# A change to a kernel

A Trainium2 kernel in Tile for eight cores. Each change is traced through the code before it is run; then its result is given, and at the end why.

## The reference

~~~python
import numpy as np
import jax
import jax.numpy as jnp
def _softmax(x, axis=-1):
    return jax.nn.softmax(x, axis=axis)
def _gelu(x):
    return jax.nn.gelu(x, approximate=True)
def _silu(x):
    return jax.nn.silu(x)
def _sigmoid(x):
    return jax.nn.sigmoid(x)
def _layernorm(x, axis=-1, eps=1e-05):
    m = jnp.mean(x, axis=axis, keepdims=True)
    v = jnp.var(x, axis=axis, keepdims=True)
    return (x - m) / jnp.sqrt(v + eps)
def _scatter_add(tgt, idx, src, axis=0):
    return tgt.at[idx].add(src)
def _segment_sum(src, seg, n):
    return jax.ops.segment_sum(src, seg, n)
kernel_name = 'mk_prb_d1_jaxref_r8_3d9be5'
def setup_float32(seed: int=0):
    np.random.seed(seed)
    _w = jnp.asarray
    def _L0_attn_setup():
        import jax, jax.numpy as jnp
        import numpy as np
        HEADS = 16
        key = jax.random.key(0)
        k1, k2, k3, k4 = jax.random.split(key, 4)
        C, T, E = (8, 512, 128)
        D = E // HEADS
        x = jax.random.normal(k1, (C, T, E), dtype=jnp.float32)
        Wq = jax.random.normal(k2, (D, D), dtype=jnp.float32) * (1.0 / np.sqrt(D))
        Wk = jax.random.normal(k3, (D, D), dtype=jnp.float32) * (1.0 / np.sqrt(D))
        Wv = jax.random.normal(k4, (D, D), dtype=jnp.float32) * (1.0 / np.sqrt(D))
        return {'x': x, 'Wq': Wq, 'Wk': Wk, 'Wv': Wv}
    _L0_attn_in = _L0_attn_setup()
    def _L0_ffn_setup():
        import jax, jax.numpy as jnp
        import numpy as np
        DIM = 128
        INTER = 176
        N_EXPERTS = 16
        TOPK = 2
        N_SHARED = 2
        SHARED_INTER = N_SHARED * INTER
        ROUTE_SCALE = 1.0
        key = jax.random.key(0)
        ks = jax.random.split(key, 16)
        s = 0.02
        return {'x': jax.random.normal(ks[0], (2, 256, DIM), dtype=jnp.float32), 'gate_w': jax.random.normal(ks[1], (DIM, N_EXPERTS), dtype=jnp.float32) * s, 'gate_b': jnp.zeros((N_EXPERTS,), dtype=jnp.float32), 'w1': jax.random.normal(ks[2], (N_EXPERTS, DIM, INTER), dtype=jnp.float32) * s, 'b1': jnp.zeros((N_EXPERTS, INTER), dtype=jnp.float32), 'w3': jax.random.normal(ks[3], (N_EXPERTS, DIM, INTER), dtype=jnp.float32) * s, 'b3': jnp.zeros((N_EXPERTS, INTER), dtype=jnp.float32), 'w2': jax.random.normal(ks[4], (N_EXPERTS, INTER, DIM), dtype=jnp.float32) * s, 'b2': jnp.zeros((N_EXPERTS, DIM), dtype=jnp.float32), 'sw1': jax.random.normal(ks[5], (DIM, SHARED_INTER), dtype=jnp.float32) * s, 'sb1': jax.random.normal(ks[6], (SHARED_INTER,), dtype=jnp.float32) * s, 'sw3': jax.random.normal(ks[7], (DIM, SHARED_INTER), dtype=jnp.float32) * s, 'sb3': jax.random.normal(ks[8], (SHARED_INTER,), dtype=jnp.float32) * s, 'sw2': jax.random.normal(ks[9], (SHARED_INTER, DIM), dtype=jnp.float32) * s, 'sb2': jax.random.normal(ks[10], (DIM,), dtype=jnp.float32) * s}
    _L0_ffn_in = _L0_ffn_setup()
    _d = {'L0_attn_x': _L0_attn_in['x'], 'L0_attn_Wq': _L0_attn_in['Wq'], 'L0_attn_Wk': _L0_attn_in['Wk'], 'L0_attn_Wv': _L0_attn_in['Wv'], 'L0_ffn_gate_w': _L0_ffn_in['gate_w'], 'L0_ffn_gate_b': _L0_ffn_in['gate_b'], 'L0_ffn_w1': _L0_ffn_in['w1'], 'L0_ffn_b1': _L0_ffn_in['b1'], 'L0_ffn_w3': _L0_ffn_in['w3'], 'L0_ffn_b3': _L0_ffn_in['b3'], 'L0_ffn_w2': _L0_ffn_in['w2'], 'L0_ffn_b2': _L0_ffn_in['b2'], 'L0_ffn_sw1': _L0_ffn_in['sw1'], 'L0_ffn_sb1': _L0_ffn_in['sb1'], 'L0_ffn_sw3': _L0_ffn_in['sw3'], 'L0_ffn_sb3': _L0_ffn_in['sb3'], 'L0_ffn_sw2': _L0_ffn_in['sw2'], 'L0_ffn_sb2': _L0_ffn_in['sb2']}
    _x0 = _d['L0_attn_x']
    _d['L0_attn_x'] = jax.random.normal(jax.random.fold_in(jax.random.key(0), 1), (16, 256, 128), dtype=_x0.dtype)
    del _x0
    return _d
def reference_float32(L0_attn_x, L0_attn_Wq, L0_attn_Wk, L0_attn_Wv, L0_ffn_gate_w, L0_ffn_gate_b, L0_ffn_w1, L0_ffn_b1, L0_ffn_w3, L0_ffn_b3, L0_ffn_w2, L0_ffn_b2, L0_ffn_sw1, L0_ffn_sb1, L0_ffn_sw3, L0_ffn_sb3, L0_ffn_sw2, L0_ffn_sb2):
    def _L0_attn_ref(x, Wq, Wk, Wv):
        import jax, jax.numpy as jnp
        import numpy as np
        HEADS = 16
        C, T, E = x.shape
        H = HEADS
        D = E // H
        xr = x.reshape(C, T, H, D)
        q = jnp.einsum('cthd,ed->cthe', xr, Wq)
        k = jnp.einsum('cthd,ed->cthe', xr, Wk)
        v = jnp.einsum('cthd,ed->cthe', xr, Wv)
        diag_scores = jnp.einsum('cthd,cthd->cth', q, k) / jnp.sqrt(jnp.asarray(E, x.dtype))
        probs = jax.nn.softmax(diag_scores, axis=0)
        vsum = v.sum(axis=1)
        attn = probs[..., None] * vsum[:, None, :, :]
        return attn.reshape(C, T, E)
    def _L0_ffn_ref(x, gate_w, gate_b, w1, b1, w3, b3, w2, b2, sw1, sb1, sw3, sb3, sw2, sb2):
        import jax, jax.numpy as jnp
        import numpy as np
        DIM = 128
        INTER = 176
        N_EXPERTS = 16
        TOPK = 2
        N_SHARED = 2
        SHARED_INTER = N_SHARED * INTER
        ROUTE_SCALE = 1.0
        shape = x.shape
        xf = x.reshape(-1, DIM)
        logits = xf @ gate_w + gate_b
        scores = jax.nn.softmax(logits.astype(jnp.float32), axis=-1)
        top_vals, top_idx = jax.lax.top_k(scores, TOPK)
        weights = (top_vals * ROUTE_SCALE).astype(x.dtype)
        cw = (jax.nn.one_hot(top_idx, N_EXPERTS, dtype=x.dtype) * weights[..., None]).sum(axis=1)
        h = jnp.einsum('td,edh->teh', xf, w1) + b1
        g = jnp.einsum('td,edh->teh', xf, w3) + b3
        a = jax.nn.silu(h) * g
        y = jnp.einsum('teh,ehd,te->td', a, w2, cw) + cw @ b2
        z = jax.nn.silu(xf @ sw1 + sb1) * (xf @ sw3 + sb3) @ sw2 + sb2
        return (y + z).reshape(shape)
    x = L0_attn_x
    xn = _layernorm(x, axis=-1)
    x = x + _L0_attn_ref(xn, L0_attn_Wq, L0_attn_Wk, L0_attn_Wv) + _L0_ffn_ref(xn, L0_ffn_gate_w, L0_ffn_gate_b, L0_ffn_w1, L0_ffn_b1, L0_ffn_w3, L0_ffn_b3, L0_ffn_w2, L0_ffn_b2, L0_ffn_sw1, L0_ffn_sb1, L0_ffn_sw3, L0_ffn_sb3, L0_ffn_sw2, L0_ffn_sb2)
    return x
_drawn_inputs = setup_float32
def setup_float32(seed=0):
    import zlib
    import numpy as np
    out = dict(_drawn_inputs(seed))
    spreads = {'L0_ffn_gate_b': (0.0, 0.8),
     'L0_ffn_b1': (0.0, 0.8),
     'L0_ffn_b3': (0.0, 0.8),
     'L0_ffn_b2': (0.0, 0.8)}
    factors = {'L0_ffn_gate_w': 7.468,
     'L0_ffn_w1': 8.0,
     'L0_ffn_w3': 8.0,
     'L0_ffn_w2': 8.0,
     'L0_ffn_sw1': 8.0,
     'L0_ffn_sb1': 8.0,
     'L0_ffn_sw3': 8.0,
     'L0_ffn_sb3': 8.0,
     'L0_ffn_sw2': 8.0,
     'L0_ffn_sb2': 18.143}
    for name, (base, spread) in spreads.items():
        noise = np.random.default_rng([zlib.crc32(name.encode()), seed]).standard_normal(out[name].shape)
        drawn = base * np.exp(spread * noise) if base else spread * noise
        out[name] = jnp.asarray(drawn.astype(out[name].dtype))
    for name, factor in factors.items():
        out[name] = (out[name] * factor).astype(out[name].dtype)
    return out
def setup_inputs():
    return {k: jnp.asarray(v).astype(jnp.bfloat16) for k, v in setup_float32(0).items()}
def reference(**inputs):
    out = reference_float32(**{k: v.astype(jnp.float32) for k, v in inputs.items()})
    return jax.tree.map(lambda v: v.astype(jnp.bfloat16), out)
~~~

## The kernel

This version passes the check below.

~~~python
from contextlib import ExitStack
import numpy as np
import ml_dtypes
import concourse.bass as bass
import concourse.tile as tile
from concourse import mybir
from concourse.replica_groups import (
    PhysicalAddress,
    get_dma_mask_from_physical,
    logical_to_physical_core_id,
)
BF = mybir.dt.bfloat16
F32 = mybir.dt.float32
ALU = mybir.AluOpType
ACTF = mybir.ActivationFunctionType
AX = mybir.AxisListType
GROUPS = [list(range(8))]
NG, NJ = 2, 11
SHW = [112, 112, 128]
N_SH = 3
N_T = N_SH + NG * NJ
VIA_ACT = {4, 7, 9, 12, 14, 17, 19, 22}
ON_DVE = {1, 3, 5, 8, 10, 13, 15, 18, 20, 21}
def input_shard_spec():
    return {"L0_attn_x": (None, ("core_a", "core_b", "hbm"), None)}
def _consts():
    p = np.arange(128)
    c16 = (p[:, None] // 8 == np.arange(16)[None, :]).astype(np.float64)
    a = np.concatenate([np.eye(128), c16], axis=1)
    hs = np.zeros((128, 4, 4, 16))
    he = np.zeros((128, 4, 128))
    for q in range(4):
        hs[:, q, q, :] = c16
        he[16 * q:16 * q + 16, q, :] = c16.T
    r16 = np.zeros((128, 128))
    r16[:16] = c16.T
    i8 = np.zeros((128, 128))
    i8[:8] = np.tile(np.eye(8), (1, 16))
    e8 = np.zeros((128, 2, 128))
    for g in range(2):
        e8[np.arange(128) // 16 + 8 * g, g, np.arange(128)] = 1.0
    c = np.concatenate([r16, i8, e8.reshape(128, 256)], axis=1)[:16]
    b = np.concatenate([hs.reshape(128, 256), he.reshape(128, 512)], axis=1)
    return [m.astype(ml_dtypes.bfloat16) for m in (a, b, c)]
def kernel(tc, ins, outs):
    nc = tc.nc
    V, S, G, T = nc.vector, nc.scalar, nc.gpsimd, nc.tensor
    out = outs[0][:, :, :]
    ins = {k.removeprefix("L0_"): v[(slice(None),) * len(v.shape)] for k, v in ins.items()}
    ca_np, cb_np, cs_np = _consts()
    ca_d = nc.inline_tensor(ca_np, name="ca_const")
    cb_d = nc.inline_tensor(cb_np, name="cb_const")
    cs_d = nc.inline_tensor(cs_np, name="cs_const")
    x = ins["attn_x"]
    with (
        tc.sbuf_pool(name="w", bufs=1) as wp,
        tc.sbuf_pool(name="s", bufs=4) as sp,
        tc.sbuf_pool(name="a0", bufs=8) as a0p,
        tc.sbuf_pool(name="a", bufs=8) as ap_,
        tc.psum_pool(name="pm", bufs=2) as pm,
        tc.psum_pool(name="ph", bufs=2) as ph,
        tc.psum_pool(name="pg", bufs=3) as pg,
        tc.psum_pool(name="py", bufs=1) as py,
        ExitStack() as stack,
    ):
        sched = ExitStack()
        sched.enter_context(tc.manual_schedule())
        def sb(shape, dt, name):
            return wp.tile(shape, dt, name=name)
        x_sb = sb([128, 4, 128], BF, "x_sb")
        ca = sb([128, 144], BF, "ca")
        gw = sb([128, 16], BF, "gw")
        gb = sb([128, 16], BF, "gb")
        sw1 = sb([128, 352], BF, "sw1")
        sw3 = sb([128, 352], BF, "sw3")
        sbr = sb([128, 6], BF, "sbr")
        w1 = [sb([128, 8, 176], BF, f"w1_{g}") for g in range(NG)]
        w3 = [sb([128, 8, 176], BF, f"w3_{g}") for g in range(NG)]
        w2 = [sb([128, NJ, 128], BF, f"w2_{g}") for g in range(NG)]
        cb = sb([128, 768], BF, "cb")
        cs16 = sb([16, 512], BF, "cs16")
        wqkv = sb([8, 3, 128], BF, "wqkv")
        br = sb([128, 2, NG, NJ], BF, "br")
        sw2 = sb([128, 3, 128], BF, "sw2")
        b2 = sb([16, 128], BF, "b2")
        cwT = sb([16, 512], BF, "cwT")
        ident = ca[:, 0:128]
        c16 = ca[:, 128:144]
        hs = cb[:, 0:256].rearrange("p (q m) -> p q m", q=4)
        he = cb[0:64, 256:768]
        r16 = cs16[:, 0:128]
        i8 = cs16[0:8, 128:256]
        e8 = cs16[:, 256:512].rearrange("e (g p) -> e g p", g=2)
        SY = nc.sync
        def windows(v, row):
            return bass.AP(v.tensor, v.offset, [[row, 128], [112 * row, 3], [1, row]])
        def load_w13(g):
            SY.dma_start(out=w1[g][:], in_=ins["ffn_w1"][8 * g:8 * g + 8].rearrange("e d h -> d e h"))
            SY.dma_start(out=w3[g][:], in_=ins["ffn_w3"][8 * g:8 * g + 8].rearrange("e d h -> d e h"))
        def load_w2(g):
            SY.dma_start(out=w2[g][:].rearrange("p j d -> p (j d)"),
                         in_=ins["ffn_w2"][8 * g:8 * g + 8].rearrange("e h d -> (e h d)").rearrange("(p f) -> p f", p=128))
        SY.dma_start(out=x_sb[:].rearrange("p q d -> p (q d)"), in_=x.rearrange("c (t q) d -> (c t) (q d)", q=4))
        S.dma_start(out=ca[:], in_=ca_d[:, :])
        S.dma_start(out=gw[:], in_=ins["ffn_gate_w"])
        S.dma_start(out=gb[:], in_=ins["ffn_gate_b"][None, :].to_broadcast([128, 16]))
        SY.dma_start(out=sw1[:], in_=ins["ffn_sw1"])
        SY.dma_start(out=sw3[:], in_=ins["ffn_sw3"])
        load_w13(0)
        SY.dma_start(out=cs16[:], in_=cs_d[:, :])
        SY.dma_start(out=sw2[:], in_=windows(ins["ffn_sw2"], 128))
        SY.dma_start(out=sw2[112:113, 0, :], in_=ins["ffn_sb2"][None, :])
        load_w2(0)
        SY.dma_start(out=cb[:], in_=cb_d[:, :])
        load_w13(1)
        load_w2(1)
        for k, nm in enumerate(("ffn_sb1", "ffn_sb3")):
            G.dma_start(out=sbr[:, 3 * k:3 * k + 3], in_=windows(ins[nm], 1).rearrange("p j o -> p (j o)"), allow_slow_non_contiguous=True)
        for k, nm in enumerate(("ffn_b1", "ffn_b3")):
            G.dma_start(out=br[:, k, :, :], in_=ins[nm].flatten().rearrange("(g p j) -> p g j", g=NG, j=NJ))
        for k, nm in enumerate(("attn_Wq", "attn_Wk", "attn_Wv")):
            G.dma_start(out=wqkv[:, k, :].rearrange("e (h d) -> e h d", h=16), in_=ins[nm][:, None, :].to_broadcast([8, 16, 8]))
        G.dma_start(out=b2[:], in_=ins["ffn_b2"])
        rstd = sb([128, 4], F32, "rstd")
        mv = sb([128, 4, 2], F32, "mv")
        eps = sb([128, 1], F32, "eps")
        ones = sb([128, 512], BF, "ones")
        V.memset(ones[:], 1.0)
        V.memset(eps[:], 1e-5)
        warm = sb([128, 1], F32, "warm")
        S.activation(out=warm[:], in_=eps[:], func=ACTF.Sqrt)
        dummy = pm.tile([128, 512], F32, name="dummy", tag="pm")
        def keep_warm(n, width=512):
            for _ in range(n):
                T.matmul(out=dummy[:, 0:width], lhsT=ones[:, 0:128], rhs=ones[:, 0:width], start=True, stop=True)
        st = sb([128, 4, 6], F32, "st")
        xn = sb([128, 4, 128], BF, "xn")
        xT = sb([128, 512], BF, "xT")
        cs = sb([128, 16], F32, "cs")
        lg = sb([128, 4, 16], F32, "lg")
        xnT = sb([128, 512], BF, "xnT")
        bc = lambda a: a.to_broadcast([128, 4, 16])
        keep_warm(5)
        for q in range(4):
            V.bn_stats(out=st[:, q, :], in_=x_sb[:, q, :])
        for q in range(4):
            V.bn_aggr(out=mv[:, q, :], in_=st[:, q, :])
        pxT = ph.tile([128, 512], BF, name="pxT", tag="h")
        for q in range(4):
            T.transpose(out=pxT[:, 128 * q:128 * q + 128], in_=x_sb[:, q, :], identity=ident)
        plg = pg.tile([128, 5, 16], F32, name="plg", tag="g")
        T.matmul(out=plg[:, 4, :], lhsT=ones[:, 0:128], rhs=gw[:], start=True, stop=True)
        keep_warm(2)
        S.activation(out=rstd[:], in_=mv[:, :, 1], func=ACTF.Sqrt, bias=eps[:], scale=1.0)
        S.copy(out=xT[:], in_=pxT[:])
        S.activation(out=warm[:], in_=eps[:], func=ACTF.Silu)
        V.tensor_copy(out=cs[:], in_=plg[:, 4, :])
        V.tensor_tensor(out=lg[:], in0=bc(cs[:, None, :]), in1=bc(mv[:, :, 0:1]), op=ALU.mult)
        V.reciprocal(out=rstd[:], in_=rstd[:])
        G.tensor_scalar(out=xn[:, 3, :], in0=x_sb[:, 3, :], scalar1=mv[:, 3, 0:1], scalar2=rstd[:, 3:4], op0=ALU.subtract, op1=ALU.mult)
        for q in range(3):
            V.tensor_scalar(out=xn[:, q, :], in0=x_sb[:, q, :], scalar1=mv[:, q, 0:1], scalar2=rstd[:, q:q + 1], op0=ALU.subtract, op1=ALU.mult)
        for q in range(4):
            T.matmul(out=plg[:, q, :], lhsT=xT[:, 128 * q:128 * q + 128], rhs=gw[:], start=True, stop=True)
        keep_warm(1)
        pxn = ph.tile([128, 512], BF, name="pxn", tag="h")
        for q in range(4):
            T.transpose(out=pxn[:, 128 * q:128 * q + 128], in_=xn[:, q, :], identity=ident)
        V.tensor_copy(out=xnT[:, 0:256], in_=pxn[:, 0:256])
        V.tensor_copy(out=xnT[:, 256:512], in_=pxn[:, 256:512])
        V.tensor_tensor(out=lg[:], in0=plg[:, 0:4, :], in1=lg[:], op=ALU.subtract)
        V.tensor_tensor(out=lg[:], in0=lg[:], in1=bc(rstd[:, :, None]), op=ALU.mult)
        V.tensor_tensor(out=lg[:], in0=lg[:], in1=bc(gb[:, None, :]), op=ALU.add)
        yacc = py.tile([128, 4, 128], F32, name="yacc")
        yflat = yacc[:].rearrange("p q d -> p (q d)")
        T.matmul(out=yflat, lhsT=ident, rhs=x_sb[:].rearrange("p q d -> p (q d)"), start=True, stop=False, skip_group_check=True)
        sbr32 = sb([128, 6], F32, "sbr32")
        br32 = sb([128, 2, NG, NJ], F32, "br32")
        G.tensor_copy(out=sbr32[:], in_=sbr[:])
        G.tensor_copy(out=br32[:], in_=br[:])
        gath = sb([128, 8, 512], BF, "gath")
        G.memset(gath[:].rearrange("p r f -> p (r f)").bitcast(F32), 0.0)
        tiles = {}
        w1f = [w[:].rearrange("d e h -> d (e h)").rearrange("d (p j) -> d p j", j=NJ) for w in w1]
        w3f = [w[:].rearrange("d e h -> d (e h)").rearrange("d (p j) -> d p j", j=NJ) for w in w3]
        cwB = [sb([128, 512], BF, f"cwB{g}") for g in range(NG)]
        def wts(i):
            if i < N_SH:
                m = SHW[i]
                return sw1[:, 112 * i:112 * i + m], sw3[:, 112 * i:112 * i + m], sbr32[0:m, i:i + 1], sbr32[0:m, 3 + i:4 + i], m
            g, j = divmod(i - N_SH, NJ)
            return w1f[g][:, :, j], w3f[g][:, :, j], br32[:, 0, g, j:j + 1], br32[:, 1, g, j:j + 1], 128
        def pe_hg(i):
            l1, l3, _, _, m = wts(i)
            h = ph.tile([128, 512], F32, name="h", tag="h")
            g = pg.tile([128, 512], F32, name="g", tag="g")
            T.matmul(out=h[0:m, :], lhsT=l1, rhs=xnT[:], start=True, stop=True)
            T.matmul(out=g[0:m, :], lhsT=l3, rhs=xnT[:], start=True, stop=True)
            tiles[i] = dict(h=h, g=g, m=m)
        def act_part(i):
            t = tiles[i]
            _, _, b1, b3, m = wts(i)
            t["s"] = s = sp.tile([128, 512], BF, name="s", tag="s")
            S.activation(out=s[0:m, :], in_=t["h"][0:m, :], func=ACTF.Silu, bias=b1, scale=1.0)
            if i in VIA_ACT:
                t["gs"] = gs = sp.tile([128, 512], BF, name="gs", tag="gs")
                S.activation(out=gs[:], in_=t["g"][:], func=ACTF.Identity, bias=b3, scale=1.0)
        def dve_part(i):
            t = tiles[i]
            _, _, b1, b3, m = wts(i)
            t["a0"] = a0 = a0p.tile([128, 512], BF, name="a0", tag="a0")
            if i == 0:
                V.memset(a0[96:128, :], 1.0)
            if i in VIA_ACT:
                V.tensor_tensor(out=a0[:], in0=t["gs"][:], in1=t["s"][:], op=ALU.mult)
            else:
                V.scalar_tensor_tensor(out=a0[0:m, :], in0=t["g"][0:m, :], scalar=b3, in1=t["s"][0:m, :], op0=ALU.add, op1=ALU.mult)
            if i < N_SH:
                t["a"] = a0
        def weigh(i):
            t = tiles[i]
            g, j = divmod(i - N_SH, NJ)
            t["a"] = a = ap_.tile([128, 512], BF, name="a", tag="a")
            eng = V if (i - N_SH) in ON_DVE else G
            eng.tensor_tensor(out=a[:], in0=t["a0"][:], in1=cwB[g][:], op=ALU.mult)
        def pe_y(i, last=False):
            a = tiles[i]["a"]
            if i < N_SH:
                k = (113, 112, 128)[i]
                rhs = sw2[0:k, i, :]
            else:
                g, j = divmod(i - N_SH, NJ)
                k, rhs = 128, w2[g][:, j, :]
            for q in range(4):
                T.matmul(out=yacc[:, q, :], lhsT=a[0:k, 128 * q:128 * q + 128], rhs=rhs, start=False, stop=last, skip_group_check=True)
        pe_hg(0)
        act_part(0)
        m8 = sb([128, 4, 8], F32, "m8")
        for q in range(4):
            V.max(out=m8[:, q, :], in_=lg[:, q, :])
        zz = sb([128, 4, 16], F32, "zz")
        msk = sb([128, 4, 16], F32, "msk")
        th = sb([128, 4, 16], F32, "th")
        dn = sb([128, 4, 16], F32, "dn")
        zs = sb([128, 4], F32, "zs")
        cw = sb([128, 4, 16], BF, "cw")
        V.tensor_tensor(out=zz[:], in0=lg[:], in1=bc(m8[:, :, 0:1]), op=ALU.subtract)
        S.activation(out=th[:], in_=zz[:], func=ACTF.Tanh, scale=0.5)
        V.tensor_tensor(out=msk[:], in0=lg[:], in1=bc(m8[:, :, 1:2]), op=ALU.is_ge)
        pe_hg(1)
        act_part(1)
        V.tensor_scalar(out=dn[:], in0=th[:], scalar1=-1.0, scalar2=1.0, op0=ALU.mult, op1=ALU.add)
        V.reciprocal(out=dn[:], in_=dn[:])
        V.scalar_tensor_tensor(out=zz[:], in0=th[:], scalar=1.0, in1=dn[:], op0=ALU.add, op1=ALU.mult)
        V.tensor_reduce(out=zs[:], in_=zz[:], axis=AX.X, op=ALU.add)
        V.tensor_tensor(out=msk[:], in0=msk[:], in1=zz[:], op=ALU.mult)
        V.reciprocal(out=zs[:], in_=zs[:])
        V.tensor_tensor(out=cw[:], in0=msk[:], in1=bc(zs[:, :, None]), op=ALU.mult)
        dve_part(0)
        pe_hg(2)
        act_part(2)
        pcw = pm.tile([16, 512], BF, name="pcw", tag="pm")
        for q in range(4):
            T.transpose(out=pcw[:, 128 * q:128 * q + 128], in_=cw[:, q, :], identity=ident)
        S.copy(out=cwT[:], in_=pcw[:])
        for g in range(NG):
            pcb = pm.tile([128, 512], F32, name="pcb", tag="pm")
            T.matmul(out=pcb[:], lhsT=e8[:, g, :], rhs=cwT[:], start=True, stop=True)
            S.copy(out=cwB[g][:], in_=pcb[:])
            if g == 0:
                pe_hg(3)
                act_part(3)
        dve_part(1)
        dve_part(2)
        bdv = sb([128, 128], BF, "bdv")
        bdm = sb([128, 128], BF, "bdm")
        mask3 = c16[:, :, None].to_broadcast([128, 16, 8])
        h16 = lambda a: a.rearrange("p (h e) -> p h e", h=16)
        xsT = sb([128, 16], BF, "xsT")
        mine = sb([16, 128], BF, "mine")
        every = sb([16, 8, 128], BF, "every")
        vsb = sb([128, 128], BF, "vsb")
        prod = sb([128, 512], BF, "prod")
        amx = sb([64, 8], F32, "amx")
        asm = sb([64, 8], F32, "asm")
        sc = sb([64, 128], F32, "sc")
        ath = sb([64, 128], F32, "ath")
        adn = sb([64, 128], F32, "adn")
        pT = sb([64, 128], BF, "pT")
        att = sb([128, 4, 128], BF, "att")
        tcv = lambda a: a.rearrange("p (c t) -> p t c", c=16)
        ctv = lambda a: a.rearrange("p (c t) -> p c t", c=16)
        b64 = lambda a: a[:, None, :].to_broadcast([64, 16, 8])
        hold = {}
        def v1():
            p = pm.tile([128, 2, 128], F32, name="pbd", tag="pm")
            T.matmul(out=p[:, 0, :], lhsT=wqkv[:, 2, :], rhs=i8, start=True, stop=True)
            T.matmul(out=p[:, 1, :], lhsT=wqkv[:, 0, :], rhs=wqkv[:, 1, :], start=True, stop=True)
            q_ = pm.tile([128, 16], F32, name="pxs", tag="pm")
            for q in range(4):
                T.matmul(out=q_[:], lhsT=xn[:, q, :], rhs=c16, start=q == 0, stop=q == 3)
            V.tensor_tensor(out=h16(bdv[:]), in0=h16(p[:, 0, :]), in1=mask3, op=ALU.mult)
            V.tensor_tensor(out=h16(bdm[:]), in0=h16(p[:, 1, :]), in1=mask3, op=ALU.mult)
            S.copy(out=xsT[:], in_=q_[:])
        def v2():
            p = pm.tile([16, 128], F32, name="pvs", tag="pm")
            T.matmul(out=p[:], lhsT=xsT[:], rhs=bdv[:], start=True, stop=True)
            S.copy(out=mine[:], in_=p[:])
        def v3():
            cc.remote_dma_broadcast_einops(every[:], mine[:], remote_sem=vrecv, repeat="R p f -> S p R f")
            cc.wait_inc(vrecv, 16, acquire=[every[:]])
        def u1():
            p = pm.tile([128, 512], F32, name="pu", tag="pm")
            T.matmul(out=p[:], lhsT=bdm[:], rhs=xnT[:], start=True, stop=True)
            V.tensor_tensor(out=prod[:], in0=p[:], in1=xnT[:], op=ALU.mult)
        def u2():
            p = hold["sc"] = pm.tile([64, 128], F32, name="psc", tag="pm")
            for q in range(4):
                T.matmul(out=p[:], lhsT=hs[:, q, :], rhs=prod[:, 128 * q:128 * q + 128], start=q == 0, stop=q == 3)
            V.tensor_reduce(out=amx[:], in_=tcv(p[:]), axis=AX.X, op=ALU.max)
            V.tensor_tensor(out=ctv(sc[:]), in0=ctv(p[:]), in1=b64(amx[:]), op=ALU.subtract)
            S.activation(out=ath[:], in_=sc[:], func=ACTF.Tanh, scale=float(0.5 / np.sqrt(128.0)))
        def u3():
            V.tensor_scalar(out=adn[:], in0=ath[:], scalar1=-1.0, scalar2=1.0, op0=ALU.mult, op1=ALU.add)
            V.reciprocal(out=adn[:], in_=adn[:])
            V.scalar_tensor_tensor(out=sc[:], in0=ath[:], scalar=1.0, in1=adn[:], op0=ALU.add, op1=ALU.mult)
        def u4():
            V.tensor_reduce(out=asm[:], in_=tcv(sc[:]), axis=AX.X, op=ALU.add)
            V.reciprocal(out=asm[:], in_=asm[:])
            V.tensor_tensor(out=ctv(pT[:]), in0=ctv(sc[:]), in1=b64(asm[:]), op=ALU.mult)
        def v4():
            p = pm.tile([128, 128], F32, name="pvb", tag="pm")
            for r in range(8):
                T.matmul(out=p[:], lhsT=r16, rhs=every[:, r, :], start=r == 0, stop=r == 7)
            S.copy(out=vsb[:], in_=p[:])
        def u5():
            p = pm.tile([128, 512], F32, name="ppr", tag="pm")
            T.matmul(out=p[:], lhsT=pT[:], rhs=he, start=True, stop=True)
            V.tensor_tensor(out=att[:], in0=p[:].rearrange("p (q d) -> p q d", q=4), in1=vsb[:, None, :].to_broadcast([128, 4, 128]), op=ALU.mult)
        def u6():
            T.matmul(out=yflat, lhsT=ident, rhs=att[:].rearrange("p q d -> p (q d)"), start=False, stop=False, skip_group_check=True)
        def b2_add():
            for q in range(4):
                T.matmul(out=yacc[:, q, :], lhsT=cwT[:, 128 * q:128 * q + 128], rhs=b2[:], start=False, stop=False, skip_group_check=True)
        def open_cc():
            nonlocal cc, vrecv, recv, recv2
            cc = stack.enter_context(tc.collective(replica_groups=GROUPS, shared_outs=[every[:], gath[:]], sems=3))
            vrecv, recv, recv2 = cc.sems
        cc = vrecv = recv = recv2 = None
        open_cc()
        side = {5: [v1], 6: [v2], 7: [v3], 8: [u1], 10: [u2], 11: [u3], 13: [u4], 15: [v4], 16: [u5], 17: [b2_add], 18: [u6]}
        ready = []
        for i in range(3):
            ready.append((i + 4, i))
        due_w = {}
        for i in range(4, N_T + 8):
            if i < N_T:
                pe_hg(i)
                act_part(i)
            for f in side.get(i, []):
                f()
            k = i - 1
            if N_SH <= k < N_T:
                dve_part(k)
                due_w.setdefault(max(i + (1 if (k - N_SH) in ON_DVE else 0), 7 if (k - N_SH) in ON_DVE else 0), []).append(k)
                ready.append((max(i + 3, 9), k))
            for w in due_w.pop(i, []):
                weigh(w)
            for r in [r for r in ready if r[0] <= i]:
                ready.remove(r)
                pe_y(r[1], last=r[1] == N_T - 1)
        assert not ready and not due_w
        yo = sb([128, 512], BF, "yo")
        S.copy(out=yo[:, 0:256], in_=yflat[:, 0:256])
        V.tensor_copy(out=yo[:, 256:512], in_=yflat[:, 256:512])
        sched.close()
        nc.sync.dma_start(out=out[:, 0:32, :].rearrange("c (t q) d -> c t (q d)", q=4), in_=yo[:])
        for arm in tc.SwitchCoreId([mybir.EngineType.Pool], n=128):
            rank = arm.logical % 8
            base = arm.logical - rank
            node4 = arm.pa.node_id
            dst = logical_to_physical_core_id(base, node4)
            total = [0, 0]
            for r in range(1, 8):
                far = r >= 4
                mask = get_dma_mask_from_physical(logical_to_physical_core_id(base + r, node4), dst)
                total[far] += bin(mask).count("1")
                if r == rank:
                    pa = PhysicalAddress.from_phys(dst)
                    cc.remote_dma(gath[:, r, :], yo[:], remote_sem=(recv, recv2)[far], pid=pa.pnc, routing_id=pa.rid, dma_engine_mask=mask)
            if rank == 0:
                cc.wait_inc(recv, total[0], acquire=[gath[:, 1:4, :]])
                cc.wait_inc(recv2, total[1], acquire=[gath[:, 4:8, :]])
        stack.close()
        for r, eng in zip(range(1, 8), (nc.sync, nc.scalar, nc.gpsimd, nc.sync, nc.gpsimd, nc.scalar, nc.gpsimd)):
            eng.dma_start(out=out[:, 32 * r:32 * r + 32, :].rearrange("c (t q) d -> c t (q d)", q=4), in_=gath[:, r, :])
~~~

## The check

Each version is built for the chip and then run in the instruction-level simulator with its race detector on. The run must end, and the outputs must be finite and agree with the reference within bounds. A version can fail by a data race, a semaphore race, a deadlock, NaN or inf, wrong values, a read of memory that it has not written, or a refusal by the build. The simulator fills memory that was never written with NaN and refuses most reads of bytes that still belong to an earlier tile. Tile gives a tile its slot at its first write; tiles of one tag take their slots in the order in which the code first writes them, while other ready work may be reordered; a deadlock over slots is found when the kernel is built. The race detector takes semaphore waits and drains, with what follows from them, as order. Queue order serves between TensorE's matmuls and transposes, except in the row-tile case below; on another engine it does not order a compute instruction's write after an earlier compute instruction's read, whatever the distance. It also counts as data races, when nothing orders them, two engines on one PSUM bank and 32-partition quadrant, reads included; two matmuls from different row tiles of one tiling mode into one bank and quadrant; and two Pool instructions in which different Q7 cores both read or both write the same 16 partitions, the cores being counted from each operand's start partition. A wait on an engine's compute instruction covers its earlier compute instructions. Most reads of SBUF or PSUM bytes last written under another tensor's name are refused, padding included.

## Change 1, to the kernel above

~~~diff
--- before.py
+++ after.py
@@ -19,8 +19,8 @@
 SHW = [112, 112, 128]
 N_SH = 3
 N_T = N_SH + NG * NJ
-VIA_ACT = {4, 7, 9, 12, 14, 17, 19, 22}
-ON_DVE = {1, 3, 5, 8, 10, 13, 15, 18, 20, 21}
+VIA_ACT = {0, 1, 5, 7, 9, 12, 14, 16, 18, 21}
+ON_DVE = {3, 6, 9, 12, 15, 18, 20, 21}
 def input_shard_spec():
     return {"L0_attn_x": (None, ("core_a", "core_b", "hbm"), None)}
 def _consts():
@@ -82,8 +82,8 @@
         wqkv = sb([8, 3, 128], BF, "wqkv")
         br = sb([128, 2, NG, NJ], BF, "br")
         sw2 = sb([128, 3, 128], BF, "sw2")
-        b2 = sb([16, 128], BF, "b2")
-        cwT = sb([16, 512], BF, "cwT")
+        b2 = sb([33, 128], BF, "b2")
+        cwT = sb([33, 512], BF, "cwT")
         ident = ca[:, 0:128]
         c16 = ca[:, 128:144]
         hs = cb[:, 0:256].rearrange("p (q m) -> p q m", q=4)
@@ -91,42 +91,47 @@
         r16 = cs16[:, 0:128]
         i8 = cs16[0:8, 128:256]
         e8 = cs16[:, 256:512].rearrange("e (g p) -> e g p", g=2)
+        eps = sb([128, 1], F32, "eps")
+        ones = sb([128, 512], BF, "ones")
+        V.memset(ones[:], 1.0)
+        V.memset(eps[:], 1e-5)
+        V.memset(b2[:], 0.0)
+        V.memset(cwT[:], 1.0)
         SY = nc.sync
         def windows(v, row):
             return bass.AP(v.tensor, v.offset, [[row, 128], [112 * row, 3], [1, row]])
-        def load_w13(g):
+        def load_w1(g):
             SY.dma_start(out=w1[g][:], in_=ins["ffn_w1"][8 * g:8 * g + 8].rearrange("e d h -> d e h"))
+        def load_w3(g):
             SY.dma_start(out=w3[g][:], in_=ins["ffn_w3"][8 * g:8 * g + 8].rearrange("e d h -> d e h"))
         def load_w2(g):
             SY.dma_start(out=w2[g][:].rearrange("p j d -> p (j d)"),
                          in_=ins["ffn_w2"][8 * g:8 * g + 8].rearrange("e h d -> (e h d)").rearrange("(p f) -> p f", p=128))
         SY.dma_start(out=x_sb[:].rearrange("p q d -> p (q d)"), in_=x.rearrange("c (t q) d -> (c t) (q d)", q=4))
         S.dma_start(out=ca[:], in_=ca_d[:, :])
-        S.dma_start(out=gw[:], in_=ins["ffn_gate_w"])
-        S.dma_start(out=gb[:], in_=ins["ffn_gate_b"][None, :].to_broadcast([128, 16]))
+        SY.dma_start(out=gw[:], in_=ins["ffn_gate_w"])
+        load_w1(0)
         SY.dma_start(out=sw1[:], in_=ins["ffn_sw1"])
         SY.dma_start(out=sw3[:], in_=ins["ffn_sw3"])
-        load_w13(0)
+        load_w3(0)
+        SY.dma_start(out=sw2[:], in_=windows(ins["ffn_sw2"], 128))
+        load_w2(0)
         SY.dma_start(out=cs16[:], in_=cs_d[:, :])
-        SY.dma_start(out=sw2[:], in_=windows(ins["ffn_sw2"], 128))
-        SY.dma_start(out=sw2[112:113, 0, :], in_=ins["ffn_sb2"][None, :])
-        load_w2(0)
         SY.dma_start(out=cb[:], in_=cb_d[:, :])
-        load_w13(1)
+        load_w1(1)
+        load_w3(1)
         load_w2(1)
         for k, nm in enumerate(("ffn_sb1", "ffn_sb3")):
             G.dma_start(out=sbr[:, 3 * k:3 * k + 3], in_=windows(ins[nm], 1).rearrange("p j o -> p (j o)"), allow_slow_non_contiguous=True)
         for k, nm in enumerate(("ffn_b1", "ffn_b3")):
             G.dma_start(out=br[:, k, :, :], in_=ins[nm].flatten().rearrange("(g p j) -> p g j", g=NG, j=NJ))
+        G.dma_start(out=gb[:], in_=ins["ffn_gate_b"][None, :].to_broadcast([128, 16]))
         for k, nm in enumerate(("attn_Wq", "attn_Wk", "attn_Wv")):
             G.dma_start(out=wqkv[:, k, :].rearrange("e (h d) -> e h d", h=16), in_=ins[nm][:, None, :].to_broadcast([8, 16, 8]))
-        G.dma_start(out=b2[:], in_=ins["ffn_b2"])
+        G.dma_start(out=b2[0:16, :], in_=ins["ffn_b2"])
+        G.dma_start(out=b2[32:33, :], in_=ins["ffn_sb2"][None, :])
         rstd = sb([128, 4], F32, "rstd")
         mv = sb([128, 4, 2], F32, "mv")
-        eps = sb([128, 1], F32, "eps")
-        ones = sb([128, 512], BF, "ones")
-        V.memset(ones[:], 1.0)
-        V.memset(eps[:], 1e-5)
         warm = sb([128, 1], F32, "warm")
         S.activation(out=warm[:], in_=eps[:], func=ACTF.Sqrt)
         dummy = pm.tile([128, 512], F32, name="dummy", tag="pm")
@@ -157,8 +162,7 @@
         V.tensor_copy(out=cs[:], in_=plg[:, 4, :])
         V.tensor_tensor(out=lg[:], in0=bc(cs[:, None, :]), in1=bc(mv[:, :, 0:1]), op=ALU.mult)
         V.reciprocal(out=rstd[:], in_=rstd[:])
-        G.tensor_scalar(out=xn[:, 3, :], in0=x_sb[:, 3, :], scalar1=mv[:, 3, 0:1], scalar2=rstd[:, 3:4], op0=ALU.subtract, op1=ALU.mult)
-        for q in range(3):
+        for q in range(4):
             V.tensor_scalar(out=xn[:, q, :], in0=x_sb[:, q, :], scalar1=mv[:, q, 0:1], scalar2=rstd[:, q:q + 1], op0=ALU.subtract, op1=ALU.mult)
         for q in range(4):
             T.matmul(out=plg[:, q, :], lhsT=xT[:, 128 * q:128 * q + 128], rhs=gw[:], start=True, stop=True)
@@ -167,7 +171,7 @@
         for q in range(4):
             T.transpose(out=pxn[:, 128 * q:128 * q + 128], in_=xn[:, q, :], identity=ident)
         V.tensor_copy(out=xnT[:, 0:256], in_=pxn[:, 0:256])
-        V.tensor_copy(out=xnT[:, 256:512], in_=pxn[:, 256:512])
+        S.copy(out=xnT[:, 256:512], in_=pxn[:, 256:512])
         V.tensor_tensor(out=lg[:], in0=plg[:, 0:4, :], in1=lg[:], op=ALU.subtract)
         V.tensor_tensor(out=lg[:], in0=lg[:], in1=bc(rstd[:, :, None]), op=ALU.mult)
         V.tensor_tensor(out=lg[:], in0=lg[:], in1=bc(gb[:, None, :]), op=ALU.add)
@@ -197,27 +201,35 @@
             T.matmul(out=h[0:m, :], lhsT=l1, rhs=xnT[:], start=True, stop=True)
             T.matmul(out=g[0:m, :], lhsT=l3, rhs=xnT[:], start=True, stop=True)
             tiles[i] = dict(h=h, g=g, m=m)
+        def cuts(i):
+            return (slice(0, 256), slice(256, 512)) if i == N_T - 1 else (slice(0, 512),)
         def act_part(i):
             t = tiles[i]
             _, _, b1, b3, m = wts(i)
             t["s"] = s = sp.tile([128, 512], BF, name="s", tag="s")
-            S.activation(out=s[0:m, :], in_=t["h"][0:m, :], func=ACTF.Silu, bias=b1, scale=1.0)
+            for c in cuts(i):
+                S.activation(out=s[0:m, c], in_=t["h"][0:m, c], func=ACTF.Silu, bias=b1, scale=1.0)
             if i in VIA_ACT:
                 t["gs"] = gs = sp.tile([128, 512], BF, name="gs", tag="gs")
-                S.activation(out=gs[:], in_=t["g"][:], func=ACTF.Identity, bias=b3, scale=1.0)
+                S.activation(out=gs[0:m, :], in_=t["g"][0:m, :], func=ACTF.Identity, bias=b3, scale=1.0)
         def dve_part(i):
             t = tiles[i]
             _, _, b1, b3, m = wts(i)
             t["a0"] = a0 = a0p.tile([128, 512], BF, name="a0", tag="a0")
-            if i == 0:
-                V.memset(a0[96:128, :], 1.0)
-            if i in VIA_ACT:
-                V.tensor_tensor(out=a0[:], in0=t["gs"][:], in1=t["s"][:], op=ALU.mult)
-            else:
-                V.scalar_tensor_tensor(out=a0[0:m, :], in0=t["g"][0:m, :], scalar=b3, in1=t["s"][0:m, :], op0=ALU.add, op1=ALU.mult)
             if i < N_SH:
                 t["a"] = a0
+            if i == N_T - 1:
+                t["a"] = ap_.tile([128, 512], BF, name="a", tag="a")
+            for c in cuts(i):
+                if i in VIA_ACT:
+                    V.tensor_tensor(out=a0[0:m, c], in0=t["gs"][0:m, c], in1=t["s"][0:m, c], op=ALU.mult)
+                else:
+                    V.scalar_tensor_tensor(out=a0[0:m, c], in0=t["g"][0:m, c], scalar=b3, in1=t["s"][0:m, c], op0=ALU.add, op1=ALU.mult)
+                if i == N_T - 1:
+                    V.tensor_tensor(out=t["a"][:, c], in0=a0[:, c], in1=cwB[NG - 1][:, c], op=ALU.mult)
         def weigh(i):
+            if i == N_T - 1:
+                return
             t = tiles[i]
             g, j = divmod(i - N_SH, NJ)
             t["a"] = a = ap_.tile([128, 512], BF, name="a", tag="a")
@@ -226,8 +238,7 @@
         def pe_y(i, last=False):
             a = tiles[i]["a"]
             if i < N_SH:
-                k = (113, 112, 128)[i]
-                rhs = sw2[0:k, i, :]
+                k, rhs = SHW[i], sw2[0:SHW[i], i, :]
             else:
                 g, j = divmod(i - N_SH, NJ)
                 k, rhs = 128, w2[g][:, j, :]
@@ -235,6 +246,9 @@
                 T.matmul(out=yacc[:, q, :], lhsT=a[0:k, 128 * q:128 * q + 128], rhs=rhs, start=False, stop=last, skip_group_check=True)
         pe_hg(0)
         act_part(0)
+        pe_hg(1)
+        pe_hg(2)
+        keep_warm(2)
         m8 = sb([128, 4, 8], F32, "m8")
         for q in range(4):
             V.max(out=m8[:, q, :], in_=lg[:, q, :])
@@ -247,31 +261,32 @@
         V.tensor_tensor(out=zz[:], in0=lg[:], in1=bc(m8[:, :, 0:1]), op=ALU.subtract)
         S.activation(out=th[:], in_=zz[:], func=ACTF.Tanh, scale=0.5)
         V.tensor_tensor(out=msk[:], in0=lg[:], in1=bc(m8[:, :, 1:2]), op=ALU.is_ge)
-        pe_hg(1)
         act_part(1)
+        act_part(2)
+        dve_part(0)
         V.tensor_scalar(out=dn[:], in0=th[:], scalar1=-1.0, scalar2=1.0, op0=ALU.mult, op1=ALU.add)
         V.reciprocal(out=dn[:], in_=dn[:])
         V.scalar_tensor_tensor(out=zz[:], in0=th[:], scalar=1.0, in1=dn[:], op0=ALU.add, op1=ALU.mult)
         V.tensor_reduce(out=zs[:], in_=zz[:], axis=AX.X, op=ALU.add)
         V.tensor_tensor(out=msk[:], in0=msk[:], in1=zz[:], op=ALU.mult)
         V.reciprocal(out=zs[:], in_=zs[:])
-        V.tensor_tensor(out=cw[:], in0=msk[:], in1=bc(zs[:, :, None]), op=ALU.mult)
-        dve_part(0)
-        pe_hg(2)
-        act_part(2)
-        pcw = pm.tile([16, 512], BF, name="pcw", tag="pm")
-        for q in range(4):
-            T.transpose(out=pcw[:, 128 * q:128 * q + 128], in_=cw[:, q, :], identity=ident)
-        S.copy(out=cwT[:], in_=pcw[:])
-        for g in range(NG):
-            pcb = pm.tile([128, 512], F32, name="pcb", tag="pm")
-            T.matmul(out=pcb[:], lhsT=e8[:, g, :], rhs=cwT[:], start=True, stop=True)
-            S.copy(out=cwB[g][:], in_=pcb[:])
-            if g == 0:
-                pe_hg(3)
-                act_part(3)
+        cwx = [sb([128, 4, 8, 16], BF, f"cwx{g}") for g in range(NG)]
+        wide = [128, 4, 8, 16]
+        V.tensor_tensor(out=cwx[0][:], in0=msk[:, :, 0:8, None].to_broadcast(wide), in1=zs[:, :, None, None].to_broadcast(wide), op=ALU.mult)
+        G.tensor_tensor(out=cw[:], in0=msk[:], in1=bc(zs[:, :, None]), op=ALU.mult)
+        G.tensor_copy(out=cwx[1][:], in_=cw[:, :, 8:16, None].to_broadcast(wide))
         dve_part(1)
         dve_part(2)
+        def cw_tile(g):
+            pcb = pm.tile([128, 512], F32, name="pcb", tag="pm")
+            for q in range(4):
+                T.matmul(out=pcb[:, 128 * q:128 * q + 128], lhsT=cwx[g][:, q, :, :].rearrange("t e p -> t (e p)"), rhs=ident, start=True, stop=True)
+            S.copy(out=cwB[g][:], in_=pcb[:])
+        def cw_t():
+            pcw = pm.tile([16, 512], BF, name="pcw", tag="pm")
+            for q in range(4):
+                T.transpose(out=pcw[:, 128 * q:128 * q + 128], in_=cw[:, q, :], identity=ident)
+            S.copy(out=cwT[0:16, :], in_=pcw[:])
         bdv = sb([128, 128], BF, "bdv")
         bdm = sb([128, 128], BF, "bdm")
         mask3 = c16[:, :, None].to_broadcast([128, 16, 8])
@@ -348,12 +363,11 @@
             vrecv, recv, recv2 = cc.sems
         cc = vrecv = recv = recv2 = None
         open_cc()
-        side = {5: [v1], 6: [v2], 7: [v3], 8: [u1], 10: [u2], 11: [u3], 13: [u4], 15: [v4], 16: [u5], 17: [b2_add], 18: [u6]}
-        ready = []
-        for i in range(3):
-            ready.append((i + 4, i))
+        side = {4: [lambda: cw_tile(0)], 6: [v1], 7: [v2], 8: [v3], 9: [u1], 10: [lambda: cw_tile(1)], 11: [u2], 12: [u3], 14: [u4], 15: [cw_t],
+                17: [v4], 18: [u5], 19: [b2_add], 20: [u6]}
+        ready = [(i + 5, i) for i in range(3)]
         due_w = {}
-        for i in range(4, N_T + 8):
+        for i in range(3, N_T + 8):
             if i < N_T:
                 pe_hg(i)
                 act_part(i)
@@ -362,17 +376,17 @@
             k = i - 1
             if N_SH <= k < N_T:
                 dve_part(k)
-                due_w.setdefault(max(i + (1 if (k - N_SH) in ON_DVE else 0), 7 if (k - N_SH) in ON_DVE else 0), []).append(k)
-                ready.append((max(i + 3, 9), k))
+                due_w.setdefault(max(i + ((k - N_SH) in ON_DVE and k < N_T - 1), 5), []).append(k)
+                ready.append((max(i + 3, 8) if k < N_T - 1 else i, k))
             for w in due_w.pop(i, []):
                 weigh(w)
-            for r in [r for r in ready if r[0] <= i]:
+            for r in [r for r in ready if r[0] <= i or i == N_T]:
                 ready.remove(r)
                 pe_y(r[1], last=r[1] == N_T - 1)
         assert not ready and not due_w
         yo = sb([128, 512], BF, "yo")
         S.copy(out=yo[:, 0:256], in_=yflat[:, 0:256])
-        V.tensor_copy(out=yo[:, 256:512], in_=yflat[:, 256:512])
+        S.copy(out=yo[:, 256:512], in_=yflat[:, 256:512])
         sched.close()
         nc.sync.dma_start(out=out[:, 0:32, :].rearrange("c (t q) d -> c t (q d)", q=4), in_=yo[:])
         for arm in tc.SwitchCoreId([mybir.EngineType.Pool], n=128):
~~~

### Trace

1. The diff, in its order.
- `VIA_ACT`, `ON_DVE`: which tiles use `gs`, and which weigh on Vector.
- `b2`, `cwT`: 16 to 33 partitions, with memsets of 0.0 and 1.0; `eps` and `ones` move up.
- DMA: `load_w13` is split, loads are reordered, `gb` moves to Pool, and `ffn_sb2` goes to `b2[32:33]` instead of `sw2[112:113, 0]`.
- `xn[:, 3]` moves from Pool to Vector; the second half of `xnT` goes to ScalarE.
- `cuts`: tile 24 is done in halves and weighed inside `dve_part`. The a0 memset and the 113-row operand go.
- `pe_hg(1)`, `pe_hg(2)` and `keep_warm(2)` move forward; tags h, g, pm.
- `cwx` (two tiles [128,4,8,16]), `cw_tile`, `cw_t`; tag pm.
- `side`, `ready`, `due_w` and the loop start; the second `yo` half goes to ScalarE.

2. Bias path. Does anything still need row 112 of `sw2[:, 0, :]`? `pe_y(0)` now has `k, rhs = SHW[i], sw2[0:SHW[i], i, :]`, so k = 112. The bias enters at `b2_add`, whose `cwT[:, 128 * q:128 * q + 128]` and `b2[:]` both have K = 33. Rows 0-15 hold weights and expert biases. Rows 16-31 give 1.0 × 0.0. Row 32 gives 1.0 × sb2. All 33 rows are written under their own names: `V.memset(b2[:], 0.0)`, `V.memset(cwT[:], 1.0)`, two DMAs, and `S.copy(out=cwT[0:16, :], ...)`. Tile tracks these write-after-write pairs. The sum is right, and added once.

3. Rows 112-127 of a0, s and gs. With 0 and 1 in `VIA_ACT`, is an unwritten row read? `gs[0:m, :]` is written with m = 112; `a0[0:m, c]` reads `gs[0:m, c]` and `s[0:m, c]`; `pe_y` reads `a[0:112]`. No row from 112 up is touched for tiles 0 and 1. Tile 2 has m = 128. The bias `sbr32[0:m, 3 + i:4 + i]` has the same rows. This closes.

4. Early loads and `xn`. All four `xn` slices come from Vector after `V.reciprocal(out=rstd[:])`. `xnT[:, 0:256]` on Vector and `xnT[:, 256:512]` on ScalarE both read the one bank of `pxn` (512 bf16, 1 KiB). The Trainium skill's PSUM page makes even read against read on one bank and quadrant a collision. Both reads are of one tile, however, and Tile's bank tracker serialises a same-bank pair from two engines within a tensor. No conflict remains. Both `yo` copies now sit on ScalarE, so no pair exists there.

5. PSUM slots in the prologue. Tag h has 2: pxT, pxn, h0, h1, h2. h0 follows pxT, whose reader is the `xT` copy. h1 follows pxn, whose readers are the two `xnT` copies. h2 follows h0, which `act_part(0)` reads and which stands in the code before `pe_hg(2)`. Tag g has 3: plg, g0, g1, g2. g2 follows plg, last read by `V.tensor_tensor(out=lg[:], in0=plg[:, 0:4, :], ...)`, earlier on Vector. `act_part(0)` needs only h0, g0 and `sbr32`, so PE waiting for h2 closes no cycle.
ScalarE then runs `th`, `act_part(1)`, `act_part(2)`. `th` needs `zz`, which stands ahead of `dve_part(0)` on Vector; `dve_part(0)` needs gs0 and s0, written before `th`. No circle appears.

6. Slots in the loop. i = 3: h3 needs h1 (read by act 1) and g3 needs g0 (read by act 0), both earlier. i = 5: g5 needs g2, read by `dve_part(2)` before the loop. i = 14: g14 needs g11, read by `dve_part(11)` at i = 12; h14 needs h12. i = 24: g24 needs g21, which `VIA_ACT` sends to ScalarE at 21. Tag s: s0, s1 and s2 are live together out of 4, then s(i) frees at i + 1.
Tag pm, 2 slots: dummy, pcb0 at 4, pbd and pxs at 6, pvs at 7, pu at 9, pcb1 at 10, psc at 11, pcw at 15, pvb at 17, ppr at 18. `dummy` has its last access in the new `keep_warm(2)`, before pcb0. At 6 both slots are needed: dummy is finished and pcb0 waits for `S.copy(out=cwB[g][:], in_=pcb[:])`, already queued. This closes.

7. `cwx` operands. in0 is `msk[:, :, 0:8, None].to_broadcast(wide)`: free steps 16, 1, 0 and counts 4, 8, 16, three free dims beside the partition. The Trainium skill's page on DVE operands gives tensor_tensor three 3-D patterns. Does that count the partition? The SBUF page puts the partition count in `num_active_channels`, outside the step/num pairs, so three free dims fit. `zs` has free steps 1, 0, 0 and counts 4, 8, 16; the output is contiguous. Pool writes `cw` from SBUF and then copies its columns 8-15; both start at partition 0, so each core reads its own rows, and nothing is in PSUM. `msk` and `zs` are final by then and are not rewritten.

8. `cw_tile` arithmetic. out[m, t] = sum over k of cwx[k, q, m//16, m%16] × ident[k, t], which is cw[t, q, 8g + m//16]. Weight row p covers hidden index 11p + j, and 11p + j over 176 gives expert p//16. The layouts agree. Four matmuls with `start=True` share the bank; each clears bits for the whole bank but none adds to another's columns, so data stays. The product with 1.0 is exact.

9. First reads of `cwB`. `cw_tile(0)` runs at i = 4 and `cw_tile(1)` at 10. k = 3: `dve_part` at 4, weigh at max(4, 5) = 5. k = 14, the first of group 1: weigh at 15 or later. Every weigh is after the write in code, so Tile's dependency orders it.

10. Tail. k = 23 (20 in `ON_DVE`): dve at 24, weigh due at 25. k = 24: at 25 `dve_part(24)` writes both halves of a0 and `t["a"]`, with `m` = 128, and `weigh(24)` returns. a24 is first written before a23; could the 8 slots run out? Entries are consumed at k + 4, so at 25 only 21, 22, 23 and 24 are live. At i = 25 `or i == N_T` drains the list in order 21, 22, 23, 24, with `last` on 24. `weigh(23)` precedes the drain in the same trip. The asserts hold. At the front, tiles 0-2 are summed at 5, 6, 7 and k = 3 and 4 at 8; a0 holds under 8 tiles throughout.

11. Cross-core order. v2 at 7 gives `mine`, v3 at 8 broadcasts it and holds Pool. What precedes `mine` on PE are `pe_hg` up to 7 and `pe_y(0)`, `pe_y(1)` and `pe_y(2)`; none needs a Pool weigh after v3. `pe_y(3)` at 8 needs weigh 3, issued at 5. Thus each core reaches its send without another core's data. v4 at 17 reads `every` after `wait_inc`; the semaphores themselves are unchanged.

12. `cw_t` at 15 precedes `b2_add` at 19; `u5` at 18 precedes `u6` at 20, and all precede the closing `pe_y(24)`. SBUF grows by 2 KiB in `cwx`, far from the limit.

13. No fault followed from any step. The riskiest new access is the 33-row matmul of `cwT` and `b2`, closed by `V.memset(b2[:], 0.0)` and `V.memset(cwT[:], 1.0)`; next is the three-dim broadcast into `cwx`, whose legality rests on the reading in step 7. The forecast is a pass.

Verdict before the run: it passes the check (chance of passing: 87 in 100).

### Result

The version passed the check.

## Why change 1 passed

A near version gave wrong values:

~~~text
AssertionError: relative error 7.914633e-02 > 2e-2
assert 0.0791463341347574 < 0.02
~~~

From that version to this one:

~~~diff
--- before.py
+++ after.py
@@ -92,4 +92,10 @@
         i8 = cs16[0:8, 128:256]
         e8 = cs16[:, 256:512].rearrange("e (g p) -> e g p", g=2)
+        eps = sb([128, 1], F32, "eps")
+        ones = sb([128, 512], BF, "ones")
+        V.memset(ones[:], 1.0)
+        V.memset(eps[:], 1e-5)
+        V.memset(b2[:], 0.0)
+        V.memset(cwT[:], 1.0)
         SY = nc.sync
         def windows(v, row):
@@ -127,10 +133,4 @@
         rstd = sb([128, 4], F32, "rstd")
         mv = sb([128, 4, 2], F32, "mv")
-        eps = sb([128, 1], F32, "eps")
-        ones = sb([128, 512], BF, "ones")
-        V.memset(ones[:], 1.0)
-        V.memset(eps[:], 1e-5)
-        V.memset(b2[:], 0.0)
-        V.memset(cwT[:], 1.0)
         warm = sb([128, 1], F32, "warm")
         S.activation(out=warm[:], in_=eps[:], func=ACTF.Sqrt)
~~~

The weak place is the 33-row bias operand. `b2` receives two DMAs, `G.dma_start(out=b2[0:16, :], ...)` and `G.dma_start(out=b2[32:33, :], ...)`. `V.memset(b2[:], 0.0)` covers all 33 rows, so it overlaps both.

The code decides the case: Tile orders overlapping writes as the code writes them, so the last write in the code stays. In the passing version both memsets stand before `SY = nc.sync`, ahead of every load. The DMAs land on zeros, rows 16 to 31 keep 0.0, and `b2_add` adds the expert biases and `ffn_sb2` once.

The near version differs only in where those lines stand. There `V.memset(b2[:], 0.0)` comes after `rstd` and `mv`, hence after the DMAs. It clears rows 0 to 15 and row 32, so `b2_add` adds nothing. Nothing is unordered or unwritten, so the only symptom is the message's `relative error 7.914633e-02 > 2e-2`. The message names no buffer, but the moved lines leave only this candidate: `ones` and `eps` are written before their readers in both versions, and `V.memset(cwT[:], 1.0)` precedes the copy from `pcw` in both.

On a chip. No chip run of this version is shown, and a pass in the simulator leaves that open.

The trace in hindsight. The forecast was right. Step 2 decided it, by showing who writes all 33 rows; step 13 named the same access as riskiest. Step 2 left implicit that the memset stands before the DMAs.

Step 11 needs two corrections. "holds Pool" is not the work of the `cc.wait_inc` in `v3`, which executes nothing by default and holds no engine; later accesses to `every` wait. "What precedes `mine` on PE" wrongly includes `pe_y(2)`: at trip 7 the side functions run before the `ready` loop, so it follows `v2`. That list also leaves out the matmuls of `cw_tile(0)` at 4 and `v1` at 6, neither of which needs a Pool weigh.

Step 1 says that `keep_warm(2)` moves forward; the diff adds it, and the earlier calls stay where they were.

Step 7 reasoned from page wording whether three free dims are legal; the result settles that the build takes them.

To carry over. When a padded tile is filled by a whole-tile memset and by partial DMAs, check that the memset stands before the DMAs in the code: Tile keeps the written order, so a later memset erases the loaded rows without a race or NaN.
